# A change to a kernel

A Trainium2 kernel in Tile for eight cores. Each change is traced through the code before it is run; then its result is given, and at the end why.

## The inputs

From the reference program:

~~~python
kernel_name = 'mk_vit_tower_cls_d1_tok_img1024_r4_a092cb'
~~~

The reference program's inputs, by name, type and shape, before any split over the cores:

~~~text
x: bfloat16 [16, 3, 96, 96]
cls_tok: bfloat16 [1, 1, 256]
L0_tok_W: bfloat16 [256, 768]
L0_tok_b: bfloat16 [256]
L0_tok_cls_token: bfloat16 [1, 1, 256]
L0_tok_pos_embed: bfloat16 [1, 37, 256]
L0_attn_w_q: bfloat16 [16, 256, 64]
L0_attn_w_k: bfloat16 [16, 256, 64]
L0_attn_w_v: bfloat16 [16, 256, 64]
L0_attn_w_o: bfloat16 [1024, 256]
L0_ffn_Wr: bfloat16 [256, 8]
L0_ffn_br: bfloat16 [8]
L0_ffn_W1: bfloat16 [8, 256, 1024]
L0_ffn_b1: bfloat16 [8, 1024]
L0_ffn_W2: bfloat16 [8, 1024, 256]
L0_ffn_b2: bfloat16 [8, 256]
~~~

## The kernel

This version passes the check below.

~~~python
import numpy as np
import ml_dtypes
import concourse.bass as bass
from concourse import mybir
from concourse.engine_type import EngineType
from concourse.kernels.custom_comms.operand import DstId, remote_transfer
from concourse.masks import make_identity
from concourse.libnrt import PhysicalAddress, get_dma_mask_from_physical, logical_to_physical_core_id
BF = mybir.dt.bfloat16
F32 = mybir.dt.float32
ALU = mybir.AluOpType
ACTF = mybir.ActivationFunctionType
AX = mybir.AxisListType
NT = 76
GROUPS = [list(range(8))]
def input_shard_spec():
    return {
        "x": (("core_a", "core_b", "hbm"), None, None, None),
        "L0_ffn_W1": (("core_b", "hbm"), None, None),
        "L0_ffn_W2": (("core_b", "hbm"), None, None),
        "L0_ffn_b1": (("core_b", "hbm"), None),
    }
def _tables():
    sel = np.zeros((40, 128), np.float32)
    for b in range(2):
        for t in range(38):
            c = b * 38 + t
            if t == 0:
                sel[39, c] = 1.0
            elif t == 1:
                sel[0, c] = 1.0
                sel[38, c] = 1.0
            else:
                sel[t - 1, c] = 1.0
                sel[37, c] = 1.0
    par = np.zeros((8, 128, 36), np.float32)
    for r in range(8):
        for k in range(4):
            for c in range(8):
                par[r, :, 8 * k + c] = c < (r ^ k)
        par[r, :, 32 + r % 4] = 1
    return sel.astype(ml_dtypes.bfloat16), par.reshape(8 * 128, 36)
def _phys(arm, r):
    return logical_to_physical_core_id(arm.logical - arm.logical % 8 + r, arm.node_id_4)
def _engines(arm, s, d):
    return get_dma_mask_from_physical(_phys(arm, s), _phys(arm, d))
def _send(cc, arm, r, dst, src, sem):
    pa = PhysicalAddress.from_phys(_phys(arm, r))
    cc.remote_dma(dst, src, remote_sem=sem, pid=pa.pnc, routing_id=pa.rid,
                  dma_engine_mask=_engines(arm, arm.logical % 8, r))
def _send_quad(cc, arm, dsts, srcs, sem):
    r = arm.logical % 8
    pas = [PhysicalAddress.from_phys(_phys(arm, r ^ k)) for k in range(1, 4)]
    masks = [_engines(arm, r, r ^ k) for k in range(1, 4)]
    if len(srcs) == 1 and masks[0] == masks[1] == masks[2]:
        cc.remote_dma_fused([remote_transfer(dst_ids=[DstId(rid=pa.rid, pnc=pa.pnc) for pa in pas],
                                             dma_engine_mask=masks[0], remote_sem=sem.sem, src=srcs[0], dsts=dsts)])
    else:
        for k in range(3):
            _send(cc, arm, r ^ (k + 1), dsts[k], srcs[k % len(srcs)], sem)
    return sum(bin(_engines(arm, r ^ k, r)).count("1") for k in range(1, 4))
def kernel(tc, ins, outs):
    nc = tc.nc
    pid = nc.gpsimd.partition_id()
    sel_np, par_np = _tables()
    sel_d = nc.inline_tensor(sel_np, name="sel_tab")
    par_d = nc.inline_tensor(par_np, name="par_tab")
    x, W = ins["x"], ins["L0_tok_W"]
    W1, W2 = ins["L0_ffn_W1"], ins["L0_ffn_W2"]
    V_, S_, G_, T_ = nc.vector, nc.scalar, nc.gpsimd, nc.tensor
    POOL = [mybir.EngineType.Pool]
    with tc.sbuf_pool(name="sb", bufs=1) as P, tc.psum_pool(name="pb", bufs=8) as PB, tc.manual_schedule():
        def bank(shape, dt=F32, name="bk"):
            return PB.tile(shape, dt, name=name, tag="b")
        wpad = P.tile([128, 512], BF, name="wpad")
        V_.memset(wpad[:], 0.0)
        X = P.tile([36, 16, 6, 16], BF, name="X")
        nc.sync.dma_start(out=X[:].rearrange("q p j w -> q (p j w)"),
                          in_=x[:, :, :, :].rearrange("b c (i p) w -> (b c i) (p w)", p=16))
        ptab = P.tile([40, 256], BF, name="ptab")
        ident = P.tile([128, 128], BF, name="ident")
        make_identity(nc, ident[:])
        G_.dma_start(out=ptab[38:39], in_=ins["L0_tok_cls_token"][0])
        G_.dma_start(out=ptab[39:40], in_=ins["cls_tok"][0])
        G_.dma_start(out=ptab[37:38], in_=ins["L0_tok_b"][:].unsqueeze(0))
        sel0 = P.tile([40, 128], BF, name="sel0")
        Wsb = P.tile([128, 2, 768], BF, name="Wsb")
        S_.preload_act_table_set("abs_reciprocal_sqrt_and_small")
        S_.dma_start(out=Wsb[:, 0], in_=W[0:128, :])
        S_.dma_start(out=sel0[:], in_=sel_d[:, :])
        nc.sync.dma_start(out=Wsb[:, 1], in_=W[128:256, :])
        S_.dma_start(out=ptab[0:37], in_=ins["L0_tok_pos_embed"][0])
        wq = P.tile([128, 2, 16, 64], BF, name="wq")
        for j in range(2):
            nc.sync.dma_start(out=wq[:, j], in_=ins["L0_attn_w_q"].rearrange("h (j p) k -> j p h k", j=2)[j])
        wk = []
        for c in range(2):
            t = P.tile([128, 2, 8, 64], BF, name=f"wk{c}")
            for j in range(2):
                nc.sync.dma_start(out=t[:, j], in_=ins["L0_attn_w_k"][8 * c:8 * c + 8].rearrange("h (j p) k -> j p h k", j=2)[j])
            wk.append(t)
        wv = P.tile([128, 8, 4, 64], BF, name="wv")
        src = ins["L0_attn_w_v"].rearrange("(i x) (p j) k -> x p i (j k)", x=2, j=4)
        for xx in range(2):
            nc.sync.dma_start(out=wv[xx * 64:xx * 64 + 64].rearrange("p i j k -> p i (j k)"), in_=src[xx])
        wo = P.tile([128, 8, 256], BF, name="wo")
        nc.sync.dma_start(out=wo[:], in_=ins["L0_attn_w_o"].rearrange("(i p) d -> p i d", p=128))
        w1s, w2s = [], []
        for e in range(2):
            w1 = P.tile([128, 2, 1024], BF, name=f"w1_{e}")
            nc.sync.dma_start(out=w1[:], in_=W1[e].rearrange("(j p) h -> p j h", j=2))
            w1s.append(w1)
        for e in range(2):
            w2 = P.tile([128, 8, 256], BF, name=f"w2_{e}")
            nc.sync.dma_start(out=w2[:], in_=W2[e].rearrange("(c p) d -> p c d", p=128))
            w2s.append(w2)
        Wr = P.tile([128, 2, 8], BF, name="Wr")
        G_.dma_start(out=Wr[:], in_=ins["L0_ffn_Wr"].rearrange("(j p) e -> p j e", j=2))
        br = P.tile([1, 8], BF, name="br")
        G_.dma_start(out=br[:], in_=ins["L0_ffn_br"][:].unsqueeze(0))
        par = P.tile([128, 36], F32, name="par")
        G_.dma_start(out=par[:], in_=par_d[bass.ds(pid * 128, 128), :])
        b1r = P.tile([16, 128], BF, name="b1r")
        G_.dma_start(out=b1r[:], in_=ins["L0_ffn_b1"].rearrange("e (h p) -> (e h) p", p=128))
        b2 = P.tile([128, 256], BF, name="b2")
        V_.memset(b2[:], 0.0)
        G_.dma_start(out=b2[0:8], in_=ins["L0_ffn_b2"][:])
        xT = P.tile([128, 2, 3, 128], BF, name="xT")
        V_.memset(xT[:], 0.0)
        eps = P.tile([128, 1], F32, name="eps")
        V_.memset(eps[:], 1e-5)
        ones = P.tile([128, 128], BF, name="ones")
        V_.memset(ones[:], 1.0)
        yT2 = P.tile([128, 2, NT], BF, name="yT2")
        yT4 = P.tile([128, 4, 2, 64], BF, name="yT4")
        V_.memset(yT4[:], 0.0)
        QT = [P.tile([128, 4, 2, 64], BF, name=f"QT{ch}") for ch in range(2)]
        pes = [P.tile([128, 4, 2, 64], BF, name=f"pe{ch}") for ch in range(2)]
        for t in QT:
            V_.memset(t[:], 0.0)
        yp = P.tile([128, 3, 2, NT], BF, name="yp")
        rall = P.tile([128, 8, 8], F32, name="rall")
        rp = P.tile([128, 3, 16], F32, name="rp")
        sl = P.tile([128, 8], F32, name="sl")
        V_.memset(sl[:], 0.0)
        pin = P.tile([128, 3, 2, NT], BF, name="pin")
        fin = [P.tile([38, 8, 256], BF, name=f"fin{h}") for h in range(2)]
        rt = P.tile([128, 16], F32, name="rt")
        G_.memset(rt[:], 0.0)
        for t in pes:
            G_.memset(t[:], 0.0)
        ups = P.tile([128, 128], BF, name="ups")
        G_.memset(ups[:], 1.0)
        G_.affine_select(out=ups[:], in_=ups[:], compare_op=ALU.is_gt, fill=0.0, base=0, pattern=[[1, 128]],
                         channel_multiplier=-1)
        mk = P.tile([128, 4], BF, name="mk")
        with nc.allow_low_precision("ones and zeros"):
            V_.tensor_reduce(mk[:], ident[:].rearrange("p (k q) -> p q k", q=32)[:, 0:4], AX.X, ALU.add)
        for t in fin:
            G_.memset(t[:], 0.0)
        Go = P.tile([128, 128], BF, name="Go")
        V_.memset(Go[:], 0.0)
        spread = P.tile([16, 4, 32], BF, name="spread")
        V_.memset(spread[:], 0.0)
        V_.tensor_copy(spread[:, :, 0:4], ident[:16, 0:16].rearrange("p (k q) -> p k q", q=4))
        with tc.collective(replica_groups=GROUPS, shared_outs=[yp[:], rall[:], rp[:], pin[:], fin[0][:], fin[1][:]], sems=6) as cc:
            s_y, s_ra, s_rp, s_pin, *s_fin = cc.sems
            def warm(n, cols=512):
                junk = bank([128, 512], name="junk")
                for _ in range(n):
                    T_.matmul(junk[:, 0:cols], wpad[:, 0:128], wpad[:, 0:cols], start=True, stop=True)
            warm(5)
            xf = []
            for h in range(2):
                Xp = P.tile([36, 6, 8, 16], BF, name=f"Xp{h}")
                V_.tensor_copy(Xp[:], X[:, 8 * h:8 * h + 8].rearrange("q p j w -> q j p w"))
                xf.append(Xp[:].rearrange("q j p w -> q j (p w)"))
            xps = [bank([128, 6, 36], BF, "xps") for _ in range(2)]
            for h in range(2):
                for j in range(6):
                    T_.transpose(xps[h][:, j], xf[h][:, j], ident[:36, :36])
                for b in range(2):
                    o = xT[:, h, :, b * 38 + 2:b * 38 + 38].rearrange("p c (i j) -> p c i j", j=6)
                    i_ = xps[h][:, :, b * 18:b * 18 + 18].rearrange("p j (c i) -> p c i j", c=3)
                    (V_.tensor_copy if h == 0 else S_.copy)(o, i_)
            WT = [[P.tile([128, 3, 128], BF, name=f"WT{a}{k}") for k in range(2)] for a in range(2)]
            hps = bank([128, 256], name="hps")
            st1 = P.tile([128, 6], F32, name="st1")
            for a in range(2):
                for k in range(2):
                    ps = bank([128, 3, 128], BF, "wtp")
                    for m in range(3):
                        T_.transpose(ps[:, m], Wsb[:, a, (3 * k + m) * 128:(3 * k + m) * 128 + 128], ident[:])
                    (V_.tensor_copy if k == 0 or a == 1 else S_.copy)(WT[a][k][:], ps[:])
            warm(1, 256)
            for a in range(2):
                for m in range(6):
                    T_.matmul(hps[:, a * 128:a * 128 + 128], xT[:, m % 2, m // 2], WT[a][m // 3][:, m % 3],
                              start=(a == 0 and m == 0), stop=False)
            T_.matmul(hps[:], sel0[:], ptab[:], start=False, stop=True)
            def ln_apply(src, st, dst, nm):
                V_.bn_stats(st[:NT], src)
                ag = P.tile([128, 2], F32, name="ag" + nm)
                V_.bn_aggr(ag[:NT], st[:NT])
                rs = P.tile([128, 1], F32, name="rs" + nm)
                S_.activation(rs[:NT], ag[:NT, 1:2], ACTF.Abs_reciprocal_sqrt, bias=eps[:NT])
                V_.tensor_scalar(dst[:NT], src, ag[:NT, 0:1], rs[:NT], ALU.subtract, ALU.mult)
                return ag, rs
            ybf = P.tile([128, 256], BF, name="ybf")
            ag1, rs = ln_apply(hps[:NT], st1, ybf, "1")
            S_.preload_act_table_set("exp_and_others")
            warm(10, 256)
            yps2 = bank([128, 2, NT], BF, "yps2")
            for j in range(2):
                T_.transpose(yps2[:, j], ybf[:NT, j * 128:j * 128 + 128], ident[:NT, :NT])
            V_.tensor_copy(yT2[:], yps2[:])
            yps = bank([128, 4, NT], BF, "yps")
            for j in range(4):
                for xx in range(2):
                    T_.transpose(yps[xx * 64:xx * 64 + 64, j], ybf[:NT, j::4], ident[:NT, :NT])
            S_.copy(yT4[:, :, :, 0:38], yps[:].rearrange("p j (b t) -> p j b t", b=2))
            KT = [P.tile([128, 4, 2, 38], BF, name=f"KT{ch}") for ch in range(2)]
            HALF = (slice(0, 64), slice(64, 128))
            def qk(w, dst, cp):
                ps = bank([128, 8, 38], name="qk")
                for i in range(4):
                    for j in range(2):
                        T_.matmul(ps[:, 2 * i:2 * i + 2], w[:, j, 2 * i:2 * i + 2].rearrange("p h k -> p (h k)"),
                                  yT2[:, j], start=(j == 0), stop=(j == 1))
                cp(dst[:].rearrange("p i b t -> p (i b) t")[:, :, 0:38], ps[:])
            def scores(dst, ch, stop):
                for ii in range(4):
                    for b in range(2):
                        for r in HALF:
                            T_.matmul(dst[r, ii * 2 + b], QT[ch][r, ii, b], KT[ch][r, ii, b],
                                      start=(ii == 0 and b == 0), stop=(stop and ii == 3 and b == 1))
            nmx = []
            def row_max(ch):
                sps = bank([128, 8, 38], name="sps")
                scores(sps, ch, True)
                mx = P.tile([128, 8], BF, name=f"mx{ch}")
                with nc.allow_low_precision("row maximum as the softmax shift"):
                    V_.tensor_reduce(mx[:], sps[:], AX.X, ALU.max, negate=True)
                nmx.append(mx)
            qk(wq[:, :, 0:8], QT[0], S_.copy)
            qk(wq[:, :, 8:16], QT[1], V_.tensor_copy)
            qk(wk[0], KT[0], S_.copy)
            warm(2)
            row_max(0)
            qk(wk[1], KT[1], S_.copy)
            r1 = P.tile([128, 2], F32, name="r1")
            V_.tensor_scalar(r1[:NT, 0:1], rs[:NT], 1.0, None, ALU.add)
            V_.tensor_scalar(r1[:NT, 1:2], ag1[:NT, 0:1], rs[:NT], -1.0, ALU.mult, ALU.mult)
            hy = P.tile([128, 256], F32, name="hy")
            V_.tensor_scalar(hy[:NT], hps[:NT], r1[:NT, 0:1], r1[:NT, 1:2], ALU.mult, ALU.add)
            hyb = P.tile([128, 256], BF, name="hyb")
            G_.tensor_copy(hyb[:NT], hy[:NT])
            hyl = P.tile([128, 256], BF, name="hyl")
            G_.tensor_tensor(hyl[:NT], hy[:NT], hyb[:NT], ALU.subtract)
            psv = [bank([128, 512], name="psv") for _ in range(2)]
            def vmm(js):
                for j in js:
                    for xx, r in enumerate(HALF):
                        T_.matmul(psv[xx][:], yT4[r, j].rearrange("p b t -> p (b t)"), wv[r, :, j],
                                  start=(j == 0), stop=(j == 3))
            pus = [P.tile([128, 8, 38], BF, name=f"pu{ch}") for ch in range(2)]
            spss = {}
            def scores2(ch):
                spss[ch] = bank([128, 8, 38], name="sps2")
                scores(spss[ch], ch, False)
            def fold(ch):
                T_.matmul(spss[ch][:], ident[:], nmx[ch][:].unsqueeze(2).to_broadcast([128, 8, 38]), start=False, stop=True)
                S_.activation(pus[ch][:], spss[ch][:], ACTF.Exp, scale=0.125)
            sm = P.tile([128, 2, 8], F32, name="sm")
            rsm = P.tile([128, 2, 8], F32, name="rsm")
            def normal(ch):
                V_.tensor_reduce(sm[:, ch], pus[ch][:], AX.X, ALU.add)
                V_.reciprocal(rsm[:, ch], sm[:, ch])
                (G_ if ch == 0 else V_).tensor_tensor(pes[ch][:].rearrange("p i b t -> p (i b) t")[:, :, 0:38], pus[ch][:],
                                 rsm[:, ch].unsqueeze(2).to_broadcast([128, 8, 38]), ALU.mult)
            scores2(0)
            fold(0)
            row_max(1)
            scores2(1)
            vmm((0,))
            fold(1)
            vmm((1, 2, 3))
            normal(0)
            normal(1)
            Vs = [[P.tile([128, 256], BF, name=f"Vs{ch}{xx}") for xx in range(2)] for ch in range(2)]
            def v_copy(ch, xx):
                S_.copy(Vs[ch][xx][:], psv[xx][:, ch * 256:ch * 256 + 256])
            v_copy(0, 0)
            v_copy(0, 1)
            zT = [P.tile([128, 4, 2, 38], BF, name=f"zT{ch}") for ch in range(2)]
            ops = bank([128, 256], name="ops")
            pps, PT = [], []
            warm(2, 256)
            for ch in range(2):
                pps.append(bank([128, 4, 128], BF, "pps"))
                for ii in range(4):
                    T_.transpose(pps[ch][:, ii], pes[ch][:, ii].rearrange("p b t -> p (b t)"), ident[:])
                PT.append(P.tile([128, 4, 128], BF, name=f"PT{ch}"))
                V_.tensor_copy(PT[ch][:], pps[ch][:])
                if ch == 0:
                    warm(2, 256)
            v_copy(1, 0)
            v_copy(1, 1)
            b1p = bank([128, 128], name="b1p")
            T_.matmul(b1p[:], spread[:].rearrange("p k q -> p (k q)"), b1r[:], start=True, stop=True)
            b1 = P.tile([128, 128], BF, name="b1")
            b1tp = bank([128, 16], BF, name="b1tp")
            T_.transpose(b1tp[:], b1r[:], ident[:16, :16])
            b1T = P.tile([128, 16], F32, name="b1T")
            for k, t in enumerate((hyb, hyl)):
                T_.matmul(ops[:NT], ident[:NT, :NT], t[:NT], start=(k == 0), stop=False)
            for ch in range(2):
                zp = [bank([128, 4, 38], name="zps") for _ in range(2)]
                for ii in range(4):
                    for d in range(2):
                        for xx, r in enumerate(HALF):
                            b = xx ^ d
                            T_.matmul(zp[b][r, ii], Vs[ch][xx][b * 64:b * 64 + 38, ii * 64:ii * 64 + 64],
                                      PT[ch][b * 64:b * 64 + 38, ii, xx * 64:xx * 64 + 38], start=True, stop=True)
                for b in range(2):
                    (S_.copy if b == 0 else V_.tensor_copy)(zT[ch][:, :, b], zp[b][:])
                if ch == 0:
                    warm(2, 256)
            S_.copy(b1[:], b1p[:])
            S_.copy(b1T[:], b1tp[:])
            S_.preload_act_table_set("abs_reciprocal_sqrt_and_small")
            for ch in range(2):
                for ii in range(4):
                    i = ch * 4 + ii
                    T_.matmul(ops[:NT, :256], zT[ch][:, ii].rearrange("p b t -> p (b t)"), wo[:, i],
                              start=False, stop=(i == 7))
            warm(12, 256)
            st2 = P.tile([128, 6], F32, name="st2")
            y2b = P.tile([128, 256], BF, name="y2b")
            ln_apply(ops[:NT], st2, y2b, "2")
            S_.preload_act_table_set("gelu_and_others")
            own = [[bank([128, 4, NT], name="w1o") for _ in range(2)] for _ in range(2)]
            rows = [[slice(32 * (2 * e + c), 32 * (2 * e + c) + 4) for c in range(2)] for e in range(2)]
            lps = bank([128, 8], name="lps")
            T_.matmul(lps[:NT], ones[0:1, :NT], br[:], start=True, stop=False)
            for e in range(2):
                for c in range(2):
                    T_.matmul(own[e][c][:], b1[rows[e][c]], mk[rows[e][c]].unsqueeze(2).to_broadcast([4, 4, NT]),
                              start=True, stop=False)
            y2ps = bank([128, 2, NT], BF, "y2ps")
            for j in range(2):
                T_.transpose(y2ps[:, j], y2b[:NT, j * 128:(j + 1) * 128], ident[:NT, :NT])
            warm(1, 512)
            y2T = P.tile([128, 2, NT], BF, name="y2T")
            V_.tensor_copy(y2T[:], y2ps[:])
            for arm in tc.SwitchCoreId(POOL):
                n = _send_quad(cc, arm, [yp[:, k].rearrange("p j t -> p (j t)") for k in range(3)],
                               [y2T[:].rearrange("p j t -> p (j t)")], s_y)
                cc.wait_inc(s_y, n, acquire=[yp[:]])
            for j in range(2):
                T_.matmul(lps[:NT], y2T[:, j], Wr[:, j], start=False, stop=(j == 1))
            top = P.tile([128, 8], F32, name="top")
            V_.max(top[:NT], lps[:NT])
            V_.tensor_scalar(sl[:NT], lps[:NT], top[:NT, 1:2], None, ALU.is_ge)
            inc = cc.remote_dma_broadcast_einops(rall[:], sl[:], remote_sem=s_ra, repeat="R p f -> S p R f")
            cc.wait_inc(s_ra, inc, acquire=[rall[:]])
            fst = P.tile([128, 8], F32, name="fst")
            V_.tensor_scalar(fst[:NT], lps[:NT], top[:NT, 0:1], None, ALU.is_ge)
            dv = P.tile([128, 1], F32, name="dv")
            V_.tensor_tensor(dv[:NT], top[:NT, 0:1], top[:NT, 1:2], ALU.subtract)
            th = P.tile([128, 1], F32, name="th")
            S_.activation(th[:NT], dv[:NT], ACTF.Tanh, scale=0.5)
            V_.tensor_copy(rt[:NT, 0:8], sl[:NT])
            g2 = P.tile([128, 1], F32, name="g2")
            V_.tensor_scalar(g2[:NT], th[:NT], -0.5, 0.5, ALU.mult, ALU.add)
            gb = P.tile([128, 8], F32, name="gb")
            V_.tensor_scalar(gb[:NT], sl[:NT], g2[:NT], None, ALU.mult)
            V_.scalar_tensor_tensor(rt[:NT, 8:16], fst[:NT], th[:NT], gb[:NT], ALU.mult, ALU.add)
            for arm in tc.SwitchCoreId(POOL):
                n = _send_quad(cc, arm, [rp[:, k] for k in range(3)], [rt[:]], s_rp)
                cc.wait_inc(s_rp, n, acquire=[rp[:]])
            h2 = P.tile([128, 256], F32, name="h2")
            V_.tensor_copy(h2[:NT], ops[:NT])
            hown = [P.tile([128, 8, NT], BF, name=f"ho{e}") for e in range(2)]
            for e in range(2):
                for c in range(2):
                    for q in range(4):
                        hc = 4 * c + q
                        for j in range(2):
                            T_.matmul(own[e][c][:, q], w1s[e][:, j, hc * 128:(hc + 1) * 128], y2T[:, j],
                                      start=False, stop=(q == 3 and j == 1))
                    S_.activation(hown[e][:, 4 * c:4 * c + 4], own[e][c][:], ACTF.Gelu)
            hpar = [[P.tile([128, 4, 3, NT], BF, name=f"hp{e}{u}") for u in range(2)] for e in range(2)]
            par_ps = {}
            def w1_bias(u):
                for e in range(2):
                    for c in range(2):
                        par_ps[u, e, c] = bank([128, 2, 3, NT], name="w1p")
                        T_.matmul(par_ps[u, e, c][:].rearrange("p q k t -> p q (k t)"), b1[rows[e][c]],
                                  mk[rows[e][c], 2 * u:2 * u + 2].unsqueeze(2).to_broadcast([4, 2, 3 * NT]), start=True, stop=False)
            def w1_bank(u, e, c):
                ps = par_ps[u, e, c] if u == 0 else bank([128, 2, 3, NT], name="w1p")
                for q in range(2):
                    hc = 4 * c + 2 * u + q
                    for j in range(2):
                        T_.matmul(ps[:, q], w1s[e][:, j, hc * 128:(hc + 1) * 128], yp[:, :, j],
                                  start=(u == 1 and j == 0), stop=(j == 1 and (u == 1 or q == 1)))
                if u == 0:
                    S_.activation(hpar[e][u][:, 2 * c:2 * c + 2], ps[:], ACTF.Gelu)
                else:
                    for q in range(2):
                        hc = 8 * e + 4 * c + 2 * u + q
                        S_.activation(hpar[e][u][:, 2 * c + q], ps[:, q], ACTF.Gelu, bias=b1T[:, hc:hc + 1])
            pre = P.tile([128, 4, 8, 8], F32, name="pre")
            V_.tensor_tensor(pre[:NT], rall[:NT].rearrange("p k e -> p e k").unsqueeze(1).to_broadcast([NT, 4, 8, 8]),
                             par[:NT, 0:32].rearrange("p (a k) -> p a k", k=8).unsqueeze(2).to_broadcast([NT, 4, 8, 8]),
                             ALU.mult)
            bg = P.tile([128, 4, 8], BF, name="bg")
            with nc.allow_low_precision("integers up to 7"):
                V_.tensor_reduce(bg[:NT].rearrange("p a e -> p (a e)"), pre[:NT].rearrange("p a e k -> p (a e) k"),
                                 AX.X, ALU.add)
            S2 = P.tile([128, 4, 8], BF, name="S2")
            G4 = P.tile([128, 4, 4, 2], F32, name="G4")
            mine = par[:NT, 32:36].unsqueeze(1).unsqueeze(3)
            def rank_in(ks, src):
                V_.tensor_copy(S2[:NT, ks], src[:, :, 0:8])
                V_.tensor_tensor(G4[:NT, ks], src[:, :, 8:16].rearrange("p k (j e) -> p k j e", e=2),
                                 mine.to_broadcast([NT, ks.stop - ks.start, 4, 2]), ALU.mult)
            rank_in(slice(0, 1), rt[:NT].unsqueeze(1))
            rank_in(slice(1, 4), rp[:NT])
            w1_bias(0)
            w1_bank(0, 0, 0)
            w1_bank(0, 0, 1)
            w1_bank(0, 1, 0)
            rk = bank([128, 4, 8], name="rk")
            T_.matmul(rk[:NT], ups[:NT, :NT], S2[:NT], start=True, stop=False)
            T_.matmul(rk[:NT], ones[:NT, :NT], bg[:NT], start=False, stop=True)
            w1_bank(0, 1, 1)
            G5 = P.tile([128, 4, 4, 2], F32, name="G5")
            V_.scalar_tensor_tensor(G5[:NT].rearrange("p k j e -> p (k j e)"), rk[:NT].rearrange("p k e -> p (k e)"), 152.0,
                                    G4[:NT].rearrange("p k j e -> p (k j e)"), ALU.is_lt, ALU.mult)
            Gs = P.tile([128, 4, 2], BF, name="Gs")
            with nc.allow_low_precision("one nonzero term"):
                V_.tensor_reduce(Gs[:NT], G5[:NT].rearrange("p k j e -> p k e j"), AX.X, ALU.add)
            V_.scalar_tensor_tensor(Go[:NT, 0:8], rk[:NT, 0], 152.0, rt[:NT, 8:16], ALU.is_lt, ALU.mult)
            w1_bank(1, 0, 0)
            gpss = []
            Gb = [P.tile([128, 4, NT], BF, name=f"Gb{e}") for e in range(2)]
            for e in range(2):
                gps = bank([128, 4, NT], name="gps")
                for k in range(4):
                    T_.matmul(gps[:, k], Gs[:NT, k, e:e + 1].to_broadcast([NT, 128]), ident[:NT, :NT],
                              start=True, stop=True)
                gpss.append(gps)
            gtp = bank([128, NT], BF, "gtp")
            T_.transpose(gtp[:], Go[:NT], ident[:NT, :NT])
            gT = P.tile([128, NT], BF, name="gT")
            w1_bank(1, 0, 1)
            w1_bank(1, 1, 0)
            w1_bank(1, 1, 1)
            hgp = [[P.tile([128, 4, 3, NT], BF, name=f"hgp{e}{u}") for u in range(2)] for e in range(2)]
            hgo = [P.tile([128, 8, NT], BF, name=f"hgo{e}") for e in range(2)]
            def scale_par(e, u):
                V_.tensor_tensor(hgp[e][u][:].rearrange("p c k t -> p c (k t)"),
                                 hpar[e][u][:].rearrange("p c k t -> p c (k t)"),
                                 Gb[e][:, 1:4].rearrange("p k t -> p (k t)").unsqueeze(1).to_broadcast([128, 4, 3 * NT]),
                                 ALU.mult)
            def scale_own(e):
                V_.tensor_tensor(hgo[e][:], hown[e][:], Gb[e][:, 0].unsqueeze(1).to_broadcast([128, 8, NT]), ALU.mult)
            V_.tensor_copy(Gb[0][:], gpss[0][:])
            scale_par(0, 0)
            V_.tensor_copy(Gb[1][:], gpss[1][:])
            scale_par(1, 0)
            scale_par(0, 1)
            scale_par(1, 1)
            scale_own(0)
            scale_own(1)
            V_.tensor_copy(gT[:], gtp[:])
            acc = [bank([128, 2, NT], name="acc") for _ in range(3)]
            pout = [P.tile([128, 2, NT], BF, name=f"pout{k}") for k in range(3)]
            def w2_part(u, e, k):
                for d in range(2):
                    for q in range(4):
                        hc = 4 * (q // 2) + 2 * u + q % 2
                        T_.matmul(acc[k][:, d], w2s[e][:, hc, d * 128:(d + 1) * 128], hgp[e][u][:, q, k],
                                  start=(u == 0 and e == 0 and d == 0 and q == 0),
                                  stop=(u == 1 and e == 1 and d == 1 and q == 3))
            for e in range(2):
                for k in range(3):
                    w2_part(0, e, k)
            for k in range(3):
                for e in range(2):
                    w2_part(1, e, k)
                S_.copy(pout[k][:], acc[k][:])
            tb = bank([128, 256], name="tb")
            T_.matmul(tb[:NT], gT[:], b2[:], start=True, stop=True)
            base = P.tile([128, 256], F32, name="base")
            V_.tensor_tensor(base[:NT], tb[:NT], h2[:NT], ALU.add)
            for arm in tc.SwitchCoreId(POOL):
                n = _send_quad(cc, arm, [pin[:, k].rearrange("p j t -> p (j t)") for k in range(3)],
                               [pout[k][:].rearrange("p j t -> p (j t)") for k in range(3)], s_pin)
                cc.wait_inc(s_pin, n, acquire=[pin[:]])
            acc = [bank([128, NT], name="acco") for _ in range(2)]
            pto = [P.tile([128, NT], BF, name=f"pto{d}") for d in range(2)]
            tot = [bank([128, 128], name="tot") for _ in range(2)]
            for d in range(2):
                for e in range(2):
                    for hc in range(8):
                        T_.matmul(acc[d][:], w2s[e][:, hc, d * 128:(d + 1) * 128], hgo[e][:, hc],
                                  start=(e == 0 and hc == 0), stop=(e == 1 and hc == 7))
                (S_.copy if d == 0 else V_.tensor_copy)(pto[d][:], acc[d][:])
            res = P.tile([128, 256], BF, name="res")
            for d in range(2):
                T_.matmul(tot[d][:NT], pto[d][:], ident[:], start=True, stop=False)
            for d in range(2):
                for k in range(3):
                    T_.matmul(tot[d][:NT], pin[:, k, d], ident[:], start=False, stop=(k == 2))
                ds = slice(d * 128, (d + 1) * 128)
                V_.tensor_tensor(res[:NT, ds], tot[d][:NT], base[:NT, ds], ALU.add)
            for arm in tc.SwitchCoreId(POOL):
                r = arm.logical % 8
                for h in range(2):
                    _send(cc, arm, 0, fin[h][:, r], res[38 * h:38 * h + 38], s_fin[h])
                if r == 0:
                    n = sum(bin(_engines(arm, k, 0)).count("1") for k in range(8))
                    for h in range(2):
                        cc.wait_inc(s_fin[h], n, acquire=[fin[h][:]])
        for h in range(2):
            out = outs[0][:].flatten_outer_dims().rearrange("(r h p) f -> h p r f", h=2, p=38)[h]
            (nc.sync if h == 0 else S_).dma_start(out=out, in_=fin[h][:])
~~~

## The check

Each version is built for the chip and then run in the instruction-level simulator with its race detector on. The run must end, and the outputs must be finite and agree with the reference within bounds. A version can fail by a data race, a semaphore race, a deadlock, NaN or inf, wrong values, a read of memory that it has not written, or a refusal by the build. The simulator fills memory that was never written with NaN and refuses most reads of bytes that still belong to an earlier tile. Tile gives a tile its slot at its first write; tiles of one tag take their slots in the order in which the code first writes them, while other ready work may be reordered; a deadlock over slots is found when the kernel is built.

## Change 1, to the kernel above

~~~diff
--- before.py
+++ after.py
@@ -84,21 +84,16 @@
         G_.dma_start(out=ptab[39:40], in_=ins["cls_tok"][0])
         G_.dma_start(out=ptab[37:38], in_=ins["L0_tok_b"][:].unsqueeze(0))
         sel0 = P.tile([40, 128], BF, name="sel0")
-        Wsb = P.tile([128, 2, 768], BF, name="Wsb")
         S_.preload_act_table_set("abs_reciprocal_sqrt_and_small")
-        S_.dma_start(out=Wsb[:, 0], in_=W[0:128, :])
         S_.dma_start(out=sel0[:], in_=sel_d[:, :])
-        nc.sync.dma_start(out=Wsb[:, 1], in_=W[128:256, :])
         S_.dma_start(out=ptab[0:37], in_=ins["L0_tok_pos_embed"][0])
-        wq = P.tile([128, 2, 16, 64], BF, name="wq")
-        for j in range(2):
-            nc.sync.dma_start(out=wq[:, j], in_=ins["L0_attn_w_q"].rearrange("h (j p) k -> j p h k", j=2)[j])
-        wk = []
-        for c in range(2):
-            t = P.tile([128, 2, 8, 64], BF, name=f"wk{c}")
-            for j in range(2):
-                nc.sync.dma_start(out=t[:, j], in_=ins["L0_attn_w_k"][8 * c:8 * c + 8].rearrange("h (j p) k -> j p h k", j=2)[j])
-            wk.append(t)
+        WT = P.tile([128, 6, 256], BF, name="WT")
+        nc.sync.dma_start_transpose(out=WT[:], in_=W[:, :])
+        wqs, wks = [P.tile([128, 8, 4, 64], BF, name=f"w{nm}s") for nm in "qk"]
+        for t, nm in ((wqs, "q"), (wks, "k")):
+            src = ins["L0_attn_w_" + nm].rearrange("(x i) (p j) k -> x p i (j k)", x=2, j=4)
+            for xx in range(2):
+                nc.sync.dma_start(out=t[xx * 64:xx * 64 + 64].rearrange("p i j k -> p i (j k)"), in_=src[xx])
         wv = P.tile([128, 8, 4, 64], BF, name="wv")
         src = ins["L0_attn_w_v"].rearrange("(i x) (p j) k -> x p i (j k)", x=2, j=4)
         for xx in range(2):
@@ -114,6 +109,96 @@
             w2 = P.tile([128, 8, 256], BF, name=f"w2_{e}")
             nc.sync.dma_start(out=w2[:], in_=W2[e].rearrange("(c p) d -> p c d", p=128))
             w2s.append(w2)
+        xT = P.tile([128, 2, 3, 128], BF, name="xT")
+        V_.memset(xT[:], 0.0)
+        eps = P.tile([128, 1], F32, name="eps")
+        V_.memset(eps[:], 1e-5)
+        ones = P.tile([128, 128], BF, name="ones")
+        V_.memset(ones[:], 1.0)
+        yT4 = P.tile([128, 4, 2, 64], BF, name="yT4")
+        V_.memset(yT4[:], 0.0)
+        QT = [P.tile([128, 4, 2, 64], BF, name=f"QT{ch}") for ch in range(2)]
+        pes = [P.tile([128, 4, 2, 64], BF, name=f"pe{ch}") for ch in range(2)]
+        yp = P.tile([128, 3, 2, NT], BF, name="yp")
+        rall = P.tile([128, 8, 8], F32, name="rall")
+        rp = P.tile([128, 3, 16], F32, name="rp")
+        sl = P.tile([128, 8], F32, name="sl")
+        pin = P.tile([128, 3, 2, NT], BF, name="pin")
+        fin = [P.tile([38, 8, 256], BF, name=f"fin{h}") for h in range(2)]
+        rt = P.tile([128, 16], F32, name="rt")
+        G_.memset(rt[:], 0.0)
+        for t in pes:
+            G_.memset(t[:], 0.0)
+        G_.memset(fin[0][:], 0.0)
+        ups = P.tile([128, 128], BF, name="ups")
+        mk = P.tile([128, 4], BF, name="mk")
+        Go = P.tile([128, 128], BF, name="Go")
+        spread = P.tile([16, 4, 32], BF, name="spread")
+        def warm(n, cols=512):
+            junk = bank([128, 512], name="junk")
+            for _ in range(n):
+                T_.matmul(junk[:, 0:cols], wpad[:, 0:128], wpad[:, 0:cols], start=True, stop=True)
+        warm(5)
+        xf = []
+        for h in range(2):
+            Xp = P.tile([36, 6, 8, 16], BF, name=f"Xp{h}")
+            V_.tensor_copy(Xp[:], X[:, 8 * h:8 * h + 8].rearrange("q p j w -> q j p w"))
+            xf.append(Xp[:].rearrange("q j p w -> q j (p w)"))
+        xps = [bank([128, 6, 36], BF, "xps") for _ in range(2)]
+        for h in range(2):
+            for j in range(6):
+                T_.transpose(xps[h][:, j], xf[h][:, j], ident[:36, :36])
+            for b in range(2):
+                o = xT[:, h, :, b * 38 + 2:b * 38 + 38].rearrange("p c (i j) -> p c i j", j=6)
+                i_ = xps[h][:, :, b * 18:b * 18 + 18].rearrange("p j (c i) -> p c i j", c=3)
+                (V_.tensor_copy if h == 0 else S_.copy)(o, i_)
+        hps = bank([128, 256], name="hps")
+        st1 = P.tile([128, 6], F32, name="st1")
+        V_.memset(fin[1][:], 0.0)
+        warm(1, 512)
+        for m in range(6):
+            T_.matmul(hps[:], xT[:, m % 2, m // 2], WT[:, m], start=(m == 0), stop=False)
+        T_.matmul(hps[:], sel0[:], ptab[:], start=False, stop=True)
+        def ln_apply(src, st, dst, nm, mid=lambda: None, view=lambda t: t):
+            V_.bn_stats(st[:NT], src)
+            ag = P.tile([128, 2], F32, name="ag" + nm)
+            V_.bn_aggr(ag[:NT], st[:NT])
+            rs = P.tile([128, 1], F32, name="rs" + nm)
+            S_.activation(rs[:NT], ag[:NT, 1:2], ACTF.Abs_reciprocal_sqrt, bias=eps[:NT])
+            mid()
+            V_.tensor_scalar(dst, view(src), ag[:NT, 0:1], rs[:NT], ALU.subtract, ALU.mult)
+            return ag, rs
+        wq, wk = [[P.tile([128, 8, 64], BF, name=f"w{nm}{j}") for j in range(4)] for nm in "qk"]
+        for j in range(2):
+            G_.tensor_copy(wq[j][:], wqs[:, :, j])
+        S_.copy(wq[2][:], wqs[:, :, 2])
+        ybf = P.tile([128, 4, 64], BF, name="ybf")
+        ag1, rs = ln_apply(hps[:NT], st1, ybf[:NT].rearrange("t j p -> t p j"), "1",
+                           mid=lambda: V_.tensor_copy(wq[3][:], wqs[:, :, 3]),
+                           view=lambda t: t.rearrange("t (p j) -> t p j", j=4))
+        warm(10, 256)
+        yps = bank([128, 4, NT], BF, "yps")
+        for j in range(4):
+            for r in (slice(0, 64), slice(64, 128)):
+                T_.transpose(yps[r, j], ybf[:NT, j], ident[:NT, :NT])
+        S_.copy(yT4[:, :, :, 0:38], yps[:].rearrange("p j (b t) -> p j b t", b=2))
+        r1 = P.tile([128, 2], F32, name="r1")
+        V_.tensor_scalar(r1[:NT, 0:1], rs[:NT], 1.0, None, ALU.add)
+        V_.tensor_scalar(r1[:NT, 1:2], ag1[:NT, 0:1], rs[:NT], -1.0, ALU.mult, ALU.mult)
+        for j in range(4):
+            V_.tensor_copy(wk[j][:], wks[:, :, j])
+        hy = P.tile([128, 256], F32, name="hy")
+        S_.activation(hy[:NT], hps[:NT], ACTF.Identity, scale=r1[:NT, 0:1], bias=r1[:NT, 1:2])
+        S_.preload_act_table_set("exp_and_others")
+        for t in QT:
+            V_.memset(t[:], 0.0)
+        hyb = P.tile([128, 256], BF, name="hyb")
+        G_.tensor_copy(hyb[:NT], hy[:NT])
+        hyl = P.tile([128, 256], BF, name="hyl")
+        G_.tensor_tensor(hyl[:NT], hy[:NT], hyb[:NT], ALU.subtract)
+        G_.memset(ups[:], 1.0)
+        G_.affine_select(out=ups[:], in_=ups[:], compare_op=ALU.is_gt, fill=0.0, base=0, pattern=[[1, 128]],
+                         channel_multiplier=-1)
         Wr = P.tile([128, 2, 8], BF, name="Wr")
         G_.dma_start(out=Wr[:], in_=ins["L0_ffn_Wr"].rearrange("(j p) e -> p j e", j=2))
         br = P.tile([1, 8], BF, name="br")
@@ -123,111 +208,20 @@
         b1r = P.tile([16, 128], BF, name="b1r")
         G_.dma_start(out=b1r[:], in_=ins["L0_ffn_b1"].rearrange("e (h p) -> (e h) p", p=128))
         b2 = P.tile([128, 256], BF, name="b2")
-        V_.memset(b2[:], 0.0)
         G_.dma_start(out=b2[0:8], in_=ins["L0_ffn_b2"][:])
-        xT = P.tile([128, 2, 3, 128], BF, name="xT")
-        V_.memset(xT[:], 0.0)
-        eps = P.tile([128, 1], F32, name="eps")
-        V_.memset(eps[:], 1e-5)
-        ones = P.tile([128, 128], BF, name="ones")
-        V_.memset(ones[:], 1.0)
-        yT2 = P.tile([128, 2, NT], BF, name="yT2")
-        yT4 = P.tile([128, 4, 2, 64], BF, name="yT4")
-        V_.memset(yT4[:], 0.0)
-        QT = [P.tile([128, 4, 2, 64], BF, name=f"QT{ch}") for ch in range(2)]
-        pes = [P.tile([128, 4, 2, 64], BF, name=f"pe{ch}") for ch in range(2)]
-        for t in QT:
-            V_.memset(t[:], 0.0)
-        yp = P.tile([128, 3, 2, NT], BF, name="yp")
-        rall = P.tile([128, 8, 8], F32, name="rall")
-        rp = P.tile([128, 3, 16], F32, name="rp")
-        sl = P.tile([128, 8], F32, name="sl")
-        V_.memset(sl[:], 0.0)
-        pin = P.tile([128, 3, 2, NT], BF, name="pin")
-        fin = [P.tile([38, 8, 256], BF, name=f"fin{h}") for h in range(2)]
-        rt = P.tile([128, 16], F32, name="rt")
-        G_.memset(rt[:], 0.0)
-        for t in pes:
-            G_.memset(t[:], 0.0)
-        ups = P.tile([128, 128], BF, name="ups")
-        G_.memset(ups[:], 1.0)
-        G_.affine_select(out=ups[:], in_=ups[:], compare_op=ALU.is_gt, fill=0.0, base=0, pattern=[[1, 128]],
-                         channel_multiplier=-1)
-        mk = P.tile([128, 4], BF, name="mk")
-        with nc.allow_low_precision("ones and zeros"):
-            V_.tensor_reduce(mk[:], ident[:].rearrange("p (k q) -> p q k", q=32)[:, 0:4], AX.X, ALU.add)
-        for t in fin:
-            G_.memset(t[:], 0.0)
-        Go = P.tile([128, 128], BF, name="Go")
-        V_.memset(Go[:], 0.0)
-        spread = P.tile([16, 4, 32], BF, name="spread")
-        V_.memset(spread[:], 0.0)
-        V_.tensor_copy(spread[:, :, 0:4], ident[:16, 0:16].rearrange("p (k q) -> p k q", q=4))
         with tc.collective(replica_groups=GROUPS, shared_outs=[yp[:], rall[:], rp[:], pin[:], fin[0][:], fin[1][:]], sems=6) as cc:
             s_y, s_ra, s_rp, s_pin, *s_fin = cc.sems
-            def warm(n, cols=512):
-                junk = bank([128, 512], name="junk")
-                for _ in range(n):
-                    T_.matmul(junk[:, 0:cols], wpad[:, 0:128], wpad[:, 0:cols], start=True, stop=True)
-            warm(5)
-            xf = []
-            for h in range(2):
-                Xp = P.tile([36, 6, 8, 16], BF, name=f"Xp{h}")
-                V_.tensor_copy(Xp[:], X[:, 8 * h:8 * h + 8].rearrange("q p j w -> q j p w"))
-                xf.append(Xp[:].rearrange("q j p w -> q j (p w)"))
-            xps = [bank([128, 6, 36], BF, "xps") for _ in range(2)]
-            for h in range(2):
-                for j in range(6):
-                    T_.transpose(xps[h][:, j], xf[h][:, j], ident[:36, :36])
-                for b in range(2):
-                    o = xT[:, h, :, b * 38 + 2:b * 38 + 38].rearrange("p c (i j) -> p c i j", j=6)
-                    i_ = xps[h][:, :, b * 18:b * 18 + 18].rearrange("p j (c i) -> p c i j", c=3)
-                    (V_.tensor_copy if h == 0 else S_.copy)(o, i_)
-            WT = [[P.tile([128, 3, 128], BF, name=f"WT{a}{k}") for k in range(2)] for a in range(2)]
-            hps = bank([128, 256], name="hps")
-            st1 = P.tile([128, 6], F32, name="st1")
-            for a in range(2):
-                for k in range(2):
-                    ps = bank([128, 3, 128], BF, "wtp")
-                    for m in range(3):
-                        T_.transpose(ps[:, m], Wsb[:, a, (3 * k + m) * 128:(3 * k + m) * 128 + 128], ident[:])
-                    (V_.tensor_copy if k == 0 or a == 1 else S_.copy)(WT[a][k][:], ps[:])
-            warm(1, 256)
-            for a in range(2):
-                for m in range(6):
-                    T_.matmul(hps[:, a * 128:a * 128 + 128], xT[:, m % 2, m // 2], WT[a][m // 3][:, m % 3],
-                              start=(a == 0 and m == 0), stop=False)
-            T_.matmul(hps[:], sel0[:], ptab[:], start=False, stop=True)
-            def ln_apply(src, st, dst, nm):
-                V_.bn_stats(st[:NT], src)
-                ag = P.tile([128, 2], F32, name="ag" + nm)
-                V_.bn_aggr(ag[:NT], st[:NT])
-                rs = P.tile([128, 1], F32, name="rs" + nm)
-                S_.activation(rs[:NT], ag[:NT, 1:2], ACTF.Abs_reciprocal_sqrt, bias=eps[:NT])
-                V_.tensor_scalar(dst[:NT], src, ag[:NT, 0:1], rs[:NT], ALU.subtract, ALU.mult)
-                return ag, rs
-            ybf = P.tile([128, 256], BF, name="ybf")
-            ag1, rs = ln_apply(hps[:NT], st1, ybf, "1")
-            S_.preload_act_table_set("exp_and_others")
-            warm(10, 256)
-            yps2 = bank([128, 2, NT], BF, "yps2")
-            for j in range(2):
-                T_.transpose(yps2[:, j], ybf[:NT, j * 128:j * 128 + 128], ident[:NT, :NT])
-            V_.tensor_copy(yT2[:], yps2[:])
-            yps = bank([128, 4, NT], BF, "yps")
-            for j in range(4):
-                for xx in range(2):
-                    T_.transpose(yps[xx * 64:xx * 64 + 64, j], ybf[:NT, j::4], ident[:NT, :NT])
-            S_.copy(yT4[:, :, :, 0:38], yps[:].rearrange("p j (b t) -> p j b t", b=2))
             KT = [P.tile([128, 4, 2, 38], BF, name=f"KT{ch}") for ch in range(2)]
             HALF = (slice(0, 64), slice(64, 128))
-            def qk(w, dst, cp):
-                ps = bank([128, 8, 38], name="qk")
+            def qk(w, dst, cps):
+                ps = [bank([128, 8, 38], name="qk") for _ in range(2)]
                 for i in range(4):
-                    for j in range(2):
-                        T_.matmul(ps[:, 2 * i:2 * i + 2], w[:, j, 2 * i:2 * i + 2].rearrange("p h k -> p (h k)"),
-                                  yT2[:, j], start=(j == 0), stop=(j == 1))
-                cp(dst[:].rearrange("p i b t -> p (i b) t")[:, :, 0:38], ps[:])
+                    for j in range(4):
+                        for c, r in enumerate(HALF):
+                            T_.matmul(ps[c][:, 2 * i:2 * i + 2], w[j][r, 2 * i:2 * i + 2].rearrange("p h k -> p (h k)"),
+                                      yT4[r, j, :, 0:38], start=(j == 0), stop=(j == 3))
+                for c in range(2):
+                    cps[c](dst[c][:].rearrange("p i b t -> p (i b) t")[:, :, 0:38], ps[c][:])
             def scores(dst, ch, stop):
                 for ii in range(4):
                     for b in range(2):
@@ -242,21 +236,8 @@
                 with nc.allow_low_precision("row maximum as the softmax shift"):
                     V_.tensor_reduce(mx[:], sps[:], AX.X, ALU.max, negate=True)
                 nmx.append(mx)
-            qk(wq[:, :, 0:8], QT[0], S_.copy)
-            qk(wq[:, :, 8:16], QT[1], V_.tensor_copy)
-            qk(wk[0], KT[0], S_.copy)
-            warm(2)
-            row_max(0)
-            qk(wk[1], KT[1], S_.copy)
-            r1 = P.tile([128, 2], F32, name="r1")
-            V_.tensor_scalar(r1[:NT, 0:1], rs[:NT], 1.0, None, ALU.add)
-            V_.tensor_scalar(r1[:NT, 1:2], ag1[:NT, 0:1], rs[:NT], -1.0, ALU.mult, ALU.mult)
-            hy = P.tile([128, 256], F32, name="hy")
-            V_.tensor_scalar(hy[:NT], hps[:NT], r1[:NT, 0:1], r1[:NT, 1:2], ALU.mult, ALU.add)
-            hyb = P.tile([128, 256], BF, name="hyb")
-            G_.tensor_copy(hyb[:NT], hy[:NT])
-            hyl = P.tile([128, 256], BF, name="hyl")
-            G_.tensor_tensor(hyl[:NT], hy[:NT], hyb[:NT], ALU.subtract)
+            qk(wq, QT, (V_.tensor_copy, V_.tensor_copy))
+            qk(wk, KT, (S_.copy, S_.copy))
             psv = [bank([128, 512], name="psv") for _ in range(2)]
             def vmm(js):
                 for j in js:
@@ -278,13 +259,21 @@
                 V_.reciprocal(rsm[:, ch], sm[:, ch])
                 (G_ if ch == 0 else V_).tensor_tensor(pes[ch][:].rearrange("p i b t -> p (i b) t")[:, :, 0:38], pus[ch][:],
                                  rsm[:, ch].unsqueeze(2).to_broadcast([128, 8, 38]), ALU.mult)
+            vmm((0, 1))
+            row_max(0)
+            row_max(1)
             scores2(0)
+            vmm((2,))
             fold(0)
-            row_max(1)
             scores2(1)
-            vmm((0,))
+            vmm((3,))
             fold(1)
-            vmm((1, 2, 3))
+            V_.memset(sl[:], 0.0)
+            V_.memset(Go[:], 0.0)
+            V_.memset(spread[:], 0.0)
+            V_.tensor_copy(spread[:, :, 0:4], ident[:16, 0:16].rearrange("p (k q) -> p k q", q=4))
+            with nc.allow_low_precision("ones and zeros"):
+                V_.tensor_reduce(mk[:], ident[:].rearrange("p (k q) -> p q k", q=32)[:, 0:4], AX.X, ALU.add)
             normal(0)
             normal(1)
             Vs = [[P.tile([128, 256], BF, name=f"Vs{ch}{xx}") for xx in range(2)] for ch in range(2)]
@@ -337,7 +326,7 @@
             warm(12, 256)
             st2 = P.tile([128, 6], F32, name="st2")
             y2b = P.tile([128, 256], BF, name="y2b")
-            ln_apply(ops[:NT], st2, y2b, "2")
+            ln_apply(ops[:NT], st2, y2b[:NT], "2")
             S_.preload_act_table_set("gelu_and_others")
             own = [[bank([128, 4, NT], name="w1o") for _ in range(2)] for _ in range(2)]
             rows = [[slice(32 * (2 * e + c), 32 * (2 * e + c) + 4) for c in range(2)] for e in range(2)]
~~~

### Trace

1. Hunks in order.
 - Hunk 1 drops `Wsb`, the old `wq`/`wk` loads and their queue entries. It adds `WT` [128, 6, 256] filled by `nc.sync.dma_start_transpose`, and `wqs`/`wks` [128, 8, 4, 64] loaded in two halves.
 - Hunk 2 adds, before the small Pool loads, the tiles `xT` to `spread`, a few memsets, `warm`, the image transposes, the `hps` matmuls, LN1 with `mid` and `view`, the `wq`/`wk` copies, `yps`, `r1`, `hy` on ScalarE, `QT` memsets and `ups`.
 - Hunk 3 drops `V_.memset(b2[:], 0.0)`, the old memset block, the old front end and `yT2`, and rewrites `qk` with two banks and four j steps.
 - Hunk 4 replaces the four `qk` calls with two and removes the old `hy` block.
 - Hunk 5 reorders `vmm`, `row_max`, `scores2` and `fold`, and places the `sl`, `Go`, `spread` and `mk` writes after `fold(1)`.
 - Hunk 6 passes `y2b[:NT]` to `ln_apply`.

2. `WT` layout. The consumer is `T_.matmul(hps[:], xT[:, m % 2, m // 2], WT[:, m], ...)`. It needs WT[p, m, d] = W[d, 128m + p]. The old path transposed `Wsb[:, a, (3k+m)*128 ...]`, which gives the same block for d in 128a to 128a+127. A transpose of [256, 768] gives 768 rows, and six blocks of 128 match m = 0 to 5. The Trainium skill's DMA page asks for HWDGE, a 2-byte dtype, an SBUF destination and multiples of 16: SP, bf16, SBUF, 256 and 768 fit. It is the only transposing stream, so the corruption between two streams cannot arise. Its consumer chain through `hps` and LN leads to every remote send of this core, so those sends come later. How the builder maps the 3-D destination is not printed.

3. `hps` accumulation. m = 0 has start=True over 256 fp32 columns (1 KiB of a bank), m = 1 to 5 add, and `sel0`/`ptab` adds with stop=True. `ptab` rows 0 to 36, 37, 38 and 39 are all loaded. The group is one and unbroken.

4. LN1 layout. `ybf` is [128, 4, 64], and the destination view `t j p -> t p j` is [76, 64, 4]. The source view `t (p j) -> t p j` is [76, 64, 4] too. So ybf[t, j, p] = y[t, 4p + j]. `T_.transpose(yps[r, j], ybf[:NT, j], ...)` puts that at partition p or 64 + p, as the old stride `j::4` did. `mid` only inserts `wq[3]`'s copy on VectorE ahead of the apply. The views agree.

5. `qk` by hand. `"(x i) (p j) k -> x p i (j k)"` puts heads 0 to 7 on partitions 0 to 63 and heads 8 to 15 on 64 to 127, with d = 4p + j. For i = 0, j = 0, c = 0 the operands are `w[0][0:64, 0:2]` (64 × 128) and `yT4[0:64, 0, :, 0:38]` (64 × 76); the output is `ps[0][:, 0:2]`, 76 columns. At c = 1 the rows are 64 to 127 and the bank is `ps[1]`. At i = 3, j = 3 the group for columns 6:8 stops. Could the two row tiles meet in one bank? `ps = [bank(...) for _ in range(2)]` gives each its own. Does start at i = 1 spoil i = 0? It clears bits, not data, and i = 0 has already ended.

6. Writers of the copies: `wq[0]` and `wq[1]` on Pool, `wq[2]` on ScalarE, `wq[3]` in `mid`, and all four `wk` on VectorE. All read SBUF. `QT` is zeroed by `for t in QT: V_.memset(t[:], 0.0)` before `qk(wq, QT, ...)` fills 0:38. Every element has a writer.

7. `hy` on ScalarE is `Identity` with per-partition `scale` and `bias` from `r1`, a PSUM source and an SBUF output; scale times input plus bias matches the former multiply and add. `r1` is written just before on VectorE. Pool's `hyb` and `hyl` touch SBUF only.

8. PSUM slots. In first-write order: junk, xps0, xps1, junk, hps, junk, yps, four qk banks, psv0, psv1, sps0, sps1, sps2(0), sps2(1). Can the eight slots run into a cycle? `hps` lasts until `hy`, which needs `r1` and the ScalarE work written before it, the `yps` copy included; the qk banks go with their copies. At `scores2(1)` at most psv0, psv1, the two sps and the two sps2 are held, six in all. The sps banks are freed by VectorE reductions that wait on nothing later. From the softmax tail on, the order is the printed old one. No cycle appears.

9. Moved zero fills, each against its reader: `sl` before `V_.tensor_scalar(sl[:NT], ...)`; `Go` before `Go[:NT, 0:8]`; `spread` before the `b1p` matmul; `mk` before the `own` bias matmuls; `ups` before `rk`; `fin[0]` and `fin[1]` before the collective opens; `rt` and `pes` on Pool early. All of these are rewritten somewhere.

10. `b2` is the remaining name of the old memset list. The allocation `b2 = P.tile([128, 256], BF, name="b2")` stays and `G_.dma_start(out=b2[0:8], in_=ins["L0_ffn_b2"][:])` writes partitions 0 to 7. The line `V_.memset(b2[:], 0.0)` is removed. Does an added line zero it under another place? The added memsets cover `xT`, `eps`, `ones`, `yT4`, `rt`, `pes`, `fin`, `QT`, `ups`, `sl`, `Go` and `spread`. None names `b2`. Partitions 8 to 127, 120 × 512 bytes, have no writer.

11. Reader of those bytes: `T_.matmul(tb[:NT], gT[:], b2[:], start=True, stop=True)`, untouched by any hunk. Its moving operand covers all 128 partitions. Could zero weights hide it? `gT` rows 8 to 127 are zero because `Go` is zeroed beyond column 7, but 0 × NaN is NaN in every sum. `tb` then goes to `base`, `res`, `fin` and the output. The read happens on every core and every schedule.

12. Hunk 6: `ln_apply(ops[:NT], st2, y2b[:NT], "2")` fits the new body, which writes `dst` unsliced and has an identity `view`.

13. Weighing. The transpose's 3-D destination is the one unprinted point. The `b2` fault is certain: the bias matmul reads 120 partitions never written. The forecast is a failure by a read of unwritten memory.

Verdict before the run: it reads memory that it has not written, or goes out of bounds (chance of passing: 4 in 100).

### Result

The version read memory that it had not written, or went out of bounds.

~~~text
concourse.bass_interp.WorkerFailure: Worker process crashed during simulation: 1 (exit code 1), 2 (exit code 1), 3 (exit code 1), 4 (exit code 1), 5 (exit code 1), 6 (exit code 1), 7 (exit code 1), 8 (exit code 1)
Worker 1 raised RuntimeError: Attempt to read data for sbuf tensor b2_276 (id: 62) accessed memory that's partially uninitialized
(The other workers' errors are in this exception's `raised`, and on stderr.)
~~~

## Trying a fix

Steps 10 and 11 found it: the message's `b2_276` is `b2`, unwritten beyond its eight loaded rows, and read by the `tb` matmul. A repair must fill or exclude partitions 8 to 127; limiting both operands to eight partitions drops only zero weights and needs no memset.

~~~diff
--- before.py
+++ after.py
@@ -483,5 +483,5 @@
                 S_.copy(pout[k][:], acc[k][:])
             tb = bank([128, 256], name="tb")
-            T_.matmul(tb[:NT], gT[:], b2[:], start=True, stop=True)
+            T_.matmul(tb[:NT], gT[0:8], b2[0:8], start=True, stop=True)
             base = P.tile([128, 256], F32, name="base")
             V_.tensor_tensor(base[:NT], tb[:NT], h2[:NT], ALU.add)
~~~

The contraction now reads `b2[0:8]`, which the load writes in full, against the eight gate rows of `gT`, so the sum is unchanged and no unwritten byte is read. Both operands start at partition 0, and `tb` has its own bank with a single matmul. No slot or semaphore is added. The remaining risk is a fault that this read hid, such as a wrong layout from the transposing DMA, which would show only in the final comparison. Chance of passing: 89 in 100.

The patched version passed the check.

The pass confirms that the matmul limited to partitions 0 to 7 reads only written bytes of `b2` and that the outputs agree; the patched version was not run on a chip. The patch cures the fault: nothing reads rows 8 to 127 any more, and the rows left out had zero weights. It adds no order and gives up no part of the change. Zeroing `b2` ahead of its load would be another place.

## Why change 1 failed

The deciding rule, that never-written memory may as a rule not be read, comes from the stated check and the message. In the passing kernel the deleted `V_.memset(b2[:], 0.0)`, ahead of the load into rows 0 to 7, protected this same matmul.

On a chip the harm is unsettled (not run). `Go` is zero beyond column 7, so rows 8 to 127 of `gT` are zero. Finite leftovers in `b2` would add nothing, while leftover NaN or inf bit patterns would spoil `tb`.

The trace in hindsight. The forecast was right. Step 10 decided it by checking every added memset against `b2`, and step 11 named the reader the message implies; both hold. Recounted: 76 output columns for each `qk` matmul; at most six banks held at `scores2(1)`. Steps 2 and 13 left open how `dma_start_transpose` fills the 3-D `WT`. The patched version keeps that line and passed, which settles it for the simulator only. The same pass bears out, at the build, that the slots of step 8 form no cycle and, in the simulator, that the moved fills of step 9 suffice.

To carry over. When a block of memsets is moved or split up, match each deleted fill by tile name to an added one, or show that nothing reads the bytes that it alone wrote, above all where a later DMA fills only some partitions and a matmul contracts over all 128.
